# A change to a kernel

A Trainium2 kernel in raw Bass. Each change is traced through the code before it is run; then its result is given, and at the end why.

## The inputs

From the reference program:

~~~python
kernel_name = 'mk_decoder_postln_d1_seqx_r4_b943f8'
~~~

The reference program's inputs, by name, type and shape:

~~~text
x: float32 [32, 128, 256]
ctx_1024: float32 [32, 128, 256]
L0_attn_Wq: float32 [256, 256]
L0_attn_bq: float32 [256]
L0_attn_Wk: float32 [256, 256]
L0_attn_bk: float32 [256]
L0_attn_Wv: float32 [256, 256]
L0_attn_bv: float32 [256]
L0_attn_Wo: float32 [256, 256]
L0_attn_bo: float32 [256]
L0_attn_orf: float32 [64, 16]
L0_xattn_Wk: float32 [16, 16]
L0_xattn_Wq: float32 [16, 16]
L0_xattn_Wv: float32 [16, 16]
L0_ffn_w_gate: float32 [1024, 256]
L0_ffn_w_up: float32 [1024, 256]
L0_ffn_w_down: float32 [256, 1024]
~~~

## The kernel

This version passes the check below. Parts that the changes do not touch are left out, as marked.

~~~python
from contextlib import ExitStack
import concourse.bass as bass
from concourse import mybir
F32 = mybir.dt.float32
F16 = mybir.dt.float16
BF16 = mybir.dt.bfloat16
ACT = mybir.ActivationFunctionType
ALU = mybir.AluOpType
AX = mybir.AxisListType.X
P = 128
H = 16
D = 256
DK = D // H
M = 64
F = 1024
PAIRS = H // 2
DV = DK + 1
# ... lines 18 to 21 left out
MAGIC = 1.5 * 2.0 ** 23
# ... lines 23 to 25 left out
def decoder_kernel(nc: bass.Bass, x, ctx_in, Wq, bq, Wk, bk, Wv, bv, Wo, bo, orf,
                   xWk, xWq, xWv, w_gate, w_up, w_down, out):
    TILES = x.shape[0]
    assert x.shape == (TILES, P, D) and w_gate.shape == (F, D) and orf.shape == (M, DK)
    with ExitStack() as stack:
        def sb(name, shape, dt=F32):
            return stack.enter_context(nc.sbuf_tensor(name, shape, dt))
        def bank(name):
            return stack.enter_context(nc.psum_tensor(name, [P, 512], F32))
        def sem(name):
            return stack.enter_context(nc.semaphore(name))
        idf = sb("idf", [P, P])
        idh = sb("idh", [P, P], F16)
        idb = sb("idb", [P, P], BF16)
        mask8 = sb("mask8", [P, 8])
        mask2 = sb("mask2", [P, 2])
        maskhi = sb("maskhi", [P, 2])
        kvmask = sb("kvmask", [P, PAIRS, 2, DV])
        epsc = sb("epsc", [P, P])
        onesf = sb("onesf", [P, P])
        lneps = sb("lneps", [P, 1])
        nmagic = sb("nmagic", [P, 1])
        mhalf = sb("mhalf", [P, 1])
        mone = sb("mone", [P, 1])
        wq_hi = sb("wq_hi", [P, 2, 3 * D], F16)
        wq_lo = sb("wq_lo", [P, 2, 3 * D], F16)
        woT = sb("woT", [P, 2, D])
        bqkv = sb("bqkv", [P, 3 * D])
        bob = sb("bob", [P, D])
        orfp = sb("orfp", [P, 2, M], F16)
        gblk = sb("gblk", [P, 8, DK])
        wvp = sb("wvp", [P, 2, DK], F16)
        gateT = sb("gateT", [P, 2, F], BF16)
        upT = sb("upT", [P, 2, F], BF16)
        downT = sb("downT", [P, 8, D], BF16)
        wmean = sb("wmean", [P, 3])
# ... lines 62 to 65 left out
        wld = sb("wld", [P, 4, 2, D])
# ... lines 67 to 81 left out
        xs = sb("xs", [P, 2, D])
        xr = sb("xr", [P, 2, D])
        xpk = sb("xpk", [P, 2, D], F16)
        xT = sb("xT", [P, 4, P], F16)
        qk = sb("qk", [P, 2 * H, DK])
        vv = sb("vv", [P, 2, H, 32])
        qk2 = sb("qk2", [P, 2 * H, DK])
        qk2h = sb("qk2h", [P, 2 * H, DK // 2])
        nrm = sb("nrm", [P, H, 2])
        pkA = sb("pkA", [P, H, 4, 32], F16)
        pkAT = sb("pkAT", [P, H, P], F16)
        phq = sb("phq", [P, 2, PAIRS, P])
        phk = sb("phk", [P, H, M + 1])
        vsum = sb("vsum", [P, 4])
        kvT = sb("kvT", [P, 4, M])
        kvm = sb("kvm", [P, PAIRS, 2, DV])
        rden = sb("rden", [P, H])
        att = sb("att", [P, H, DK])
        attT = sb("attT", [P, 2, P])
        xb = sb("xb", [P, 2, D])
        x1 = sb("x1", [P, 2, D])
        cs = sb("cs", [P, 2, D])
        x1T = sb("x1T", [P, 2, P])
        pkT = sb("pkT", [P, H, 4, DK], F16)
        pkC = sb("pkC", [P, H, 4, DK], F16)
        tT = sb("tT", [P, PAIRS, P], F16)
        cT = sb("cT", [P, 2, PAIRS, P], F16)
        ctxv = sb("ctxv", [P, 2, H, 32])
        negm = sb("negm", [P, 2, 64], F16)
        pT = sb("pT", [P, 2, 2, 4, P])
        oxT = sb("oxT", [P, 4, P])
        rsum = sb("rsum", [P, H])
        ox = sb("ox", [P, H, DK])
        x2 = sb("x2", [P, 2, D])
# ... lines 116 to 121 left out
        xm = sb("xm", [P, 2, D])
        xq = sb("xq", [P, 2, D], BF16)
# ... lines 124 to 129 left out
        hcl = sb("hcl", [P, 1])
        hrec = sb("hrec", [P, 1])
        hqs = sb("hqs", [P, 2])
        sdown = sb("sdown", [P, 2])
        hm = sb("hm", [P, 2, 512])
        hq = sb("hq", [P, 2, 512], BF16)
        hqT = sb("hqT", [P, 8, P], BF16)
        ot = sb("ot", [P, 2, D])
        y = [sb(f"y{n}", [P, 2, D]) for n in "123"]
        st = [sb(f"st{n}", [P, 6]) for n in "123"]
        mv = [sb(f"mv{n}", [P, 2, 2]) for n in "123"]
# ... lines 141 to 147 stand in the diff
        at_u1 = pb[0][:, :]
        at_st0a = pb[0][:, :]
        at_phk1 = pb[1][:, :]
        at_s1b = pb[1][:, :]
        at_mT = pb[1][:, 0:64]
        at_st1b = pb[1][:, :]
        at_s0b = pb[2][:, :]
        at_g1 = pb[2][:, :]
        at_wo = pb[2][:, 0:256]
        at_phk0 = pb[3][:, :]
        at_xq = pb[3][:, 0:128]
# ... lines 159 to 165 left out
        at_num = pb[4][:, 0:H * DV]
# ... lines 167 to 174 left out
        at_qk = pb[7][:, :]
        at_x1T = pb[7][:, 0:256]
        at_st0b = pb[7][:, :]
        prep_bank = (pb[0], pb[2])
        qk_pairs = qk[:, :, :].rearrange("p (c h) d -> p c (h d)", h=2)
        w_in, orf_in, xw_in, b_in = (sem(n) for n in ("w_in", "orf_in", "xw_in", "b_in"))
        ffn_in = [sem(f"ffn_in{n}") for n in range(3)]
        ids, masks, zeroed = sem("ids"), sem("masks"), sem("zeroed")
        wsums, wmeans, scales, ternary, ffn_ps, ffn_out = (
            sem(n) for n in ("wsums", "wmeans", "scales", "ternary", "ffn_ps", "ffn_out"))
        rep, prep, prep_ps, prep_ev = sem("rep"), sem("prep"), sem("prep_ps"), sem("prep_ev")
# ... lines 186 to 195 stand in the diff
        def wait_moved(eng, name, t, par, off=0):
            if not isinstance(t, int) or t + off >= 0:
                eng.wait_ge(moved[name][(par + off) % 2], (t + off - (par + off) % 2) * 8 + 16)
        def wait(eng, name, t, off=0):
            v = t + off + 1
            if isinstance(v, int):
# ... lines 202 to 211 stand in the diff
        def landed(eng, semaphores, t, par):
            eng.wait_ge(semaphores[par], t * 8 - par * 8 + 16)
        def go(step, i, par, lag):
            t = i - lag
            if not isinstance(t, int) or 0 <= t < TILES:
                step(t, (par + lag) % 2)
        def run(eng, iteration, lags=LAGS, first=FIRST, between={}):
            for i in range(first):
                iteration(i, i % 2)
                for prepare in between.get(i, ()):
                    prepare()
            with eng.Fori(first, TILES - 1, 2) as i:
# ... lines 224 to 229 left out
        def _(sp):
            for n, w in enumerate((Wq, Wk, Wv, Wo)):
                sp.dma_start(wld[:, n, :, :], w.rearrange("(o p) i -> p o i", p=P)).then_inc(w_in, 16)
            for n, b in enumerate((bq, bk, bv)):
                sp.dma_start(bqkv[:, n * D:(n + 1) * D],
                             b.rearrange("(a n) -> a n", a=1).to_broadcast([P, D])).then_inc(b_in, 16)
            sp.dma_start(bob[:, :], bo.rearrange("(a n) -> a n", a=1).to_broadcast([P, D])).then_inc(b_in, 16)
            def load_x(t, par):
                wait(sp, "xlo", t, -2)
                sp.dma_start(xs[:, par, :], x[t]).then_inc(x_in[par], 16)
# ... lines 240 to 242 left out
            def load_c(t, par):
                wait(sp, "clo", t, -2)
                sp.dma_start(cs[:, par, :], ctx_in[t]).then_inc(c_in[par], 16)
            def store(t, par):
                wait(sp, "ot", t)
                sp.dma_start(out[t], ot[:, par, :]).then_inc(stored[par], 16)
            def transpose(o, i, name, par):
                sp.dma_start_transpose(o, i).then_inc(moved[name][par], 16)
# ... lines 251 to 253 left out
            def kT(t, par):
                wait_ahead(sp, t, ("lo", 0), ("nlo", 0), ("phk1", -1))
                transpose(pkAT[:, PAIRS:H, :], pkA[:, PAIRS:H, :, :].rearrange("p c r d -> p (c r d)"), "kT", par)
            def cT_(t, par):
                wait_ahead(sp, t, ("clo", 0))
                transpose(cT[:, par, :, :], pkC[:, :, :, :].rearrange("p h r d -> p (h r d)"), "cT", par)
            def tT_(t, par):
                wait_ahead(sp, t, ("tlo", 0), ("st1", -1))
                transpose(tT[:, :, :], pkT[:, :, :, :].rearrange("p h r d -> p (h r d)"), "tT", par)
            def hqT_(t, par):
                wait_ahead(sp, t, ("hq0", 0))
                transpose(hqT[:, :, :], hq[:, :, :].rearrange("p n f -> p (n f)"), "hqT", par)
# ... lines 266 to 276 left out
            for par in range(2):
                sp.wait_ge(stored[par], 16 * TILES // 2)
        @block.gpsimd
        def _(pool):
            g = nc.gpsimd
            eye = dict(compare_op=ALU.not_equal, fill=1.0, base=0, pattern=[[-1, P]], channel_multiplier=1)
            for m in (idf, idh, idb):
                g.memset(m[:, :], 0.0).then_inc(zeroed, 1)
            g.memset(mask8[:, :], 1.0).then_inc(zeroed, 1)
            g.memset(kvmask[:, :, :, :], 1.0).then_inc(zeroed, 1)
            g.memset(pkT[:, :, :, :], 0.0).then_inc(zeroed, 1)
            g.memset(pkC[:, :, :, :], 0.0).then_inc(zeroed, 1)
            g.memset(ctxv[:, :, :, :], 0.0).then_inc(zeroed, 1)
            g.memset(negm[:, :, :], 0.0).then_inc(zeroed, 1)
            g.memset(epsc[:, :], PHI_EPS).then_inc(zeroed, 1)
            g.memset(onesf[:, :], 1.0).then_inc(zeroed, 1)
            g.memset(mhalf[:, :], -0.5).then_inc(zeroed, 1)
            g.memset(mone[:, :], -1.0).then_inc(zeroed, 1)
            g.memset(lneps[:, :], LN_EPS).then_inc(zeroed, 1)
            g.memset(nmagic[:, :], -MAGIC).then_inc(zeroed, 1)
            g.memset(pkA[:, :, :, :], 0.0).then_inc(zeroed, 1)
            g.memset(phk[:, :, M:M + 1], PHI_EPS).then_inc(zeroed, 1)
            g.memset(vv[:, :, :, :], 0.0).then_inc(zeroed, 1)
            pool.wait_ge(zeroed, 18)
            for m in (idf, idh, idb):
                g.affine_select(out=m[:, :], in_=m[:, :], **eye).then_inc(ids, 1)
            g.memset(ctxv[:, :, :, DK:DV], 1.0).then_inc(masks, 1)
            g.memset(vv[:, :, :, DK:DV], 1.0).then_inc(masks, 1)
            g.affine_select(out=mask8[:, :], in_=mask8[:, :], compare_op=ALU.is_ge, fill=0.0, base=0,
                            pattern=[[-DK, 8]], channel_multiplier=1).then_inc(masks, 1)
            g.affine_select(out=kvmask[:, :, :, :], in_=kvmask[:, :, :, :], compare_op=ALU.is_ge, fill=0.0, base=0,
                            pattern=[[0, PAIRS], [-64, 2], [0, DV]], channel_multiplier=1).then_inc(masks, 1)
            for par in range(2):
                hot = pkC[:, par:H:2, 2, :]
                g.affine_select(out=hot, in_=hot, compare_op=ALU.not_equal, fill=1.0, base=0,
                                pattern=[[1, PAIRS], [-1, DK]], channel_multiplier=0).then_inc(masks, 1)
            pool.wait_ge(masks, 6)
            g.affine_select(out=mask8[:, :], in_=mask8[:, :], compare_op=ALU.is_ge, fill=0.0, base=DK - 1,
                            pattern=[[DK, 8]], channel_multiplier=-1).then_inc(masks, 1)
            g.affine_select(out=kvmask[:, :, :, :], in_=kvmask[:, :, :, :], compare_op=ALU.is_ge, fill=0.0, base=63,
                            pattern=[[0, PAIRS], [64, 2], [0, DV]], channel_multiplier=-1).then_inc(masks, 1)
# ... lines 318 to 327 stand in the diff
            def xb_(t, par):
                landed(pool, r_in, t, par)
                g.tensor_tensor(xb[:, par, :], xr[:, par, :], bob[:, :], ALU.add).then_inc(done["xb"], 1)
            def nf(t, par):
                wait(pool, "sq", t)
                g.tensor_tensor(qk2h[:, :, :], qk2[:, :, 0:DK // 2], qk2[:, :, DK // 2:DK], ALU.add).then_inc(
                    done["nf"], 1)
            def lo(t, par):
                wait(pool, "hi", t)
                g.tensor_tensor(pkA[:, :, 1, :], qk_pairs, pkA[:, :, 0, :], ALU.subtract).then_inc(done["lo"], 1)
            def ya2(t, par):
                wait(pool, "oxn", t)
                g.tensor_tensor(y[1][:, par, :], ox[:, :, :].rearrange("p h d -> p (h d)"), x1[:, par, :],
                                ALU.add).then_inc(done["ya2"], 1)
            def rstd(n, t, par):
                g.tensor_tensor(ve[n - 1][:, :], mv[n - 1][:, par, 1:2], lneps[:, :], ALU.add).then_inc(
                    done[f"ve{n}"], 1)
                g.tensor_tensor(nm[n - 1][:, :], mv[n - 1][:, par, 0:1], mone[:, :], ALU.mult).then_inc(
# ... lines 346 to 397 stand in the diff
                go(chi, i, par, 4)
                go(nf, i, par, 1)
                go(clo, i, par, 4)
            run(pool, iteration)
        @block.scalar
        def _(act):
            sc = nc.scalar
            act.dma_start(orf_ld[:, :], orf).then_inc(orf_in, 16)
            for n, w in enumerate((xWq, xWk, xWv)):
                act.dma_start(xw_ld[:, n, :], w).then_inc(xw_in, 16)
            act.wait_ge(x_in[0], 16)
# ... lines 409 to 413 left out
            def copy(o, i, name, scale=1.0):
                sc.activation(o, i, ACT.Copy, scale=scale).then_inc(done[name], 1)
            for n in range(4):
                act.wait_ge(prep_ps, n + 1)
                src = pb[n][:, :].rearrange("p (c o) -> p c o", c=2)
                if n < 3:
                    sc.activation(wq_hi[:, :, n * D:(n + 1) * D], src, ACT.Copy, scale=WSCALE).then_inc(prep_ev, 1)
                else:
                    sc.activation(woT[:, :, :], src, ACT.Copy).then_inc(prep_ev, 1)
            def evacuate_ffn(halves):
                for n in halves:
                    act.wait_ge(ffn_ps, n + 1)
                    src = prep_bank[n % 2][:, :].bitcast(BF16)
                    if n < 4:
                        sc.activation((gateT, upT)[n // 2][:, n % 2, :], src, ACT.Copy).then_inc(ffn_out, 1)
                    else:
                        k = 4 * (n - 4)
                        sc.activation(downT[:, k:k + 4, :], src.rearrange("p (c o) -> p c o", c=4),
                                      ACT.Copy).then_inc(ffn_out, 1)
            def evacuate_gate():
                evacuate_ffn((0, 1))
            def evacuate_rest():
                evacuate_ffn((2, 3, 4, 5))
            def xT_(t, par):
                wait(act, "xTp", t)
                copy(xT[:, :, :], at_xT.bitcast(F16).rearrange("p (c t) -> p c t", c=4), "xT")
            def sq(t, par):
                wait(act, "qk", t)
                sc.activation(qk2[:, :, :], qk[:, :, :], ACT.Square).then_inc(done["sq"], 1)
            def hi(t, par):
# ... lines 444 to 465 stand in the diff
                wait(act, "phq0", t)
                features(phq[:, par, 0:4, :], at_phq0, "ephq0")
            def ephq1(t, par):
                wait(act, "phq1", t)
                features(phq[:, par, 4:8, :], at_phq1, "ephq1")
            def ephk0(t, par):
                wait(act, "phk0", t)
                features(phk[:, 0:PAIRS, 0:M], at_phk0, "ephk0", PAIRS)
            def ephk1(t, par):
                wait(act, "phk1", t)
                features(phk[:, PAIRS:H, 0:M], at_phk1, "ephk1", PAIRS)
            def aT(t, par):
                wait(act, "aTp", t)
                copy(attT[:, :, :], at_aT.rearrange("p (c t) -> p c t", c=2), "aT")
            def x1T_(t, par):
                wait(act, "x1Tp", t)
                copy(x1T[:, :, :], at_x1T.rearrange("p (c t) -> p c t", c=2), "x1T")
            def thi(t, par):
                wait(act, "tm", t)
                copy(pkT[:, :, 0:4:3, :],
                     at_t.rearrange("p (h d) -> p h d", h=H).unsqueeze(2).to_broadcast([P, H, 2, DK]), "thi")
            def vh(t, par):
                wait(act, "vhp", t)
                copy(ctxv[:, par, :, 0:DK], at_vh.rearrange("p (h d) -> p h d", h=H), "vh", 1.0 / WSCALE)
            def mT(t, par):
                wait(act, "mTp", t)
                for p in (0, 64):
                    last = sc.activation(tT[p + 32:p + 48, :, :],
                                         at_mT.bitcast(F16)[p + 32:p + 48, :].unsqueeze(1).to_broadcast(
                                             [DK, PAIRS, P]), ACT.Copy)
                last.then_inc(done["mT"], 1)
            def softmax_exp(grp, even, odd, name):
                sc.activation(pT[:, grp, 0, :, :], even.rearrange("p (c t) -> p c t", c=4), ACT.Exp, scale=0.25)
                sc.activation(pT[:, grp, 1, :, :], odd.rearrange("p (c t) -> p c t", c=4), ACT.Exp,
                              scale=0.25).then_inc(done[name], 1)
            def p0(t, par):
                wait(act, "st0", t)
                softmax_exp(0, at_st0a, at_st0b, "p0")
            def p1(t, par):
                wait(act, "st1", t)
                softmax_exp(1, at_st1a, at_st1b, "p1")
            def oxT_(t, par):
                wait(act, "pv1", t)
                copy(oxT[:, :, :], at_pv.rearrange("p (c t) -> p c t", c=4), "oxT")
# ... lines 510 to 512 left out
            def th0(t, par):
                wait(act, "g0", t)
                wait(act, "sg", t)
                sc.activation(th[:, 0, :], at_g0, ACT.Tanh, scale=sgate[:, par:par + 1]).then_inc(done["th0"], 1)
            def th1(t, par):
                wait(act, "g1", t)
                sc.activation(th[:, 1, :], at_g1, ACT.Tanh, scale=sgate[:, par:par + 1]).then_inc(done["th1"], 1)
            def hm0(t, par):
                sc.activation(hm[:, 0, :], hh[:, 0, :], ACT.Copy, bias=MAGIC,
                              scale=hqs[:, par:par + 1]).then_inc(done["hm0"], 1)
            def hm1(t, par):
                wait(act, "hs", t)
                sc.activation(hm[:, 1, :], hh[:, 1, :], ACT.Copy, bias=MAGIC,
                              scale=hqs[:, par:par + 1]).then_inc(done["hm1"], 1)
            def iteration(i, par):
                go(hi, i, par, 2)
                go(hm1, i, par, 9)
                go(ephk0, i, par, 3)
                go(hm0, i, par, 9)
                go(oxT_, i, par, 7)
                go(ephk1, i, par, 3)
                go(xqT_, i, par, 8)
# ... lines 535 to 541 stand in the diff
                go(x1T_, i, par, 5)
# ... lines 543 to 550 stand in the diff
            run(act, iteration, between={1: (evacuate_gate,), 2: (evacuate_rest,)})
        @block.vector
        def _(dve):
            v = nc.vector
            dve.wait_ge(orf_in, 16)
            v.tensor_copy(orf_rep[:, :, :], orf_ld[:, :].unsqueeze(1).to_broadcast([M, 6, DK])).then_inc(rep, 1)
            dve.wait_ge(xw_in, 48)
            v.tensor_copy(xwq_rep[:, :, :], xw_ld[:, 0, :].unsqueeze(1).to_broadcast([DK, 8, DK])).then_inc(rep, 1)
            v.tensor_copy(xwv_rep[:, :, :], xw_ld[:, 2, :].unsqueeze(1).to_broadcast([DK, 8, DK])).then_inc(rep, 1)
            dve.wait_ge(masks, 8)
            v.tensor_reduce(mask2[:, :], mask8[:, :].rearrange("p (s h) -> p h s", h=2), AX, ALU.add).then_inc(prep, 1)
            v.tensor_reduce(maskhi[:, :], mask8[:, :].rearrange("p (j s) -> p j s", j=2)[:, :, 0:4:3], AX,
                            ALU.add).then_inc(prep, 1)
            dve.wait_ge(prep, 2)
            for n in range(3):
                dve.wait_ge(prep_ev, n + 1)
                cols = slice(n * D, (n + 1) * D)
                v.scalar_tensor_tensor(wq_lo[:, :, cols], pb[n][:, :].rearrange("p (c o) -> p c o", c=2), WSCALE,
                                       wq_hi[:, :, cols], ALU.mult, ALU.subtract).then_inc(rep, 1)
            dve.wait_ge(prep_ps, 5)
            v.tensor_tensor(orf_blk[:, :, :], pb[4][0:96, 0:M].unsqueeze(1).to_broadcast([96, 2, M]),
                            mask2[0:96, :].unsqueeze(2).to_broadcast([96, 2, M]), ALU.mult).then_inc(prep, 1)
# ... lines 573 to 578 left out
            v.tensor_scalar(orfp[96:P, :, :], mask2[96:P, :].unsqueeze(2).to_broadcast([32, 2, M]), -0.25, None,
                            ALU.mult).then_inc(prep, 1)
            v.tensor_tensor(gblk[:, :, :], pb[4][:, 64:64 + DK].unsqueeze(1).to_broadcast([P, 8, DK]),
                            mask8[:, :].unsqueeze(2).to_broadcast([P, 8, DK]), ALU.mult).then_inc(prep, 1)
            wvT = pb[4][:, 96:96 + DK]
            v.tensor_scalar(wv_hi[:, :], wvT, WSCALE, None, ALU.mult).then_inc(prep, 1)
            dve.wait_ge(prep, 9)
            v.scalar_tensor_tensor(wv_lo[:, :], wvT, WSCALE, wv_hi[:, :], ALU.mult, ALU.subtract).then_inc(prep, 1)
            dve.wait_ge(prep, 10)
            v.tensor_tensor(wv_a[:, :, :], wv_hi[:, :].unsqueeze(1).to_broadcast([P, 2, DK]),
                            maskhi[:, :].unsqueeze(2).to_broadcast([P, 2, DK]), ALU.mult).then_inc(prep, 1)
            v.tensor_tensor(wv_b[:, :, :], wv_lo[:, :].unsqueeze(1).to_broadcast([P, 2, DK]),
                            mask8[:, 1:8:4].unsqueeze(2).to_broadcast([P, 2, DK]), ALU.mult).then_inc(prep, 1)
            dve.wait_ge(prep, 12)
            v.tensor_tensor(wvp[:, :, :], wv_a[:, :, :], wv_b[:, :, :], ALU.add).then_inc(prep, 1)
            for n in range(3):
                dve.wait_ge(ffn_in[n], 16)
                v.tensor_reduce(wsum[:, n:n + 1], ffn_ld[:, n, :], AX, ALU.add,
                                apply_absolute_value=True).then_inc(wsums, 1)
            def ffn_scales():
                dve.wait_ge(wmeans, 1)
                v.tensor_scalar(wmean[:, :], prep_bank[0][:, 0:3], 1.0 / (F * D), QUANT_FLOOR, ALU.mult,
# ... lines 601 to 603 left out
                v.tensor_scalar(cgate[:, :], wmean[:, 0:1], 0.5, None, ALU.mult).then_inc(scales, 1)
                v.tensor_scalar(cprod[:, :], wmean[:, 0:1], wmean[:, 1:2], 0.5,
                                ALU.mult, ALU.mult).then_inc(scales, 1)
                v.tensor_scalar(cdown[:, :], wmean[:, 2:3], 1.0 / LEVELS, None, ALU.mult).then_inc(scales, 1)
                dve.wait_ge(scales, 5)
            def quantise(n):
                if n:
                    dve.wait_ge(ternary, 3 * n)
                v.tensor_scalar(ffn_t[:, :], ffn_ld[:, n, :], wscale[:, n:n + 1], MAGIC,
                                ALU.mult, ALU.add).then_inc(ternary, 1)
                dve.wait_ge(ternary, 3 * n + 1)
                v.tensor_scalar(ffn_ld[:, n, :], ffn_t[:, :], -MAGIC, 1.0, ALU.add, ALU.min).then_inc(ternary, 1)
# ... lines 616 to 624 left out
            def qk_(t, par):
                wait(dve, "qkm", t)
                wait(dve, "lo", t, -1)
                v.scalar_tensor_tensor(qk[:, :, :].rearrange("p h d -> p (h d)"), at_qk, 1.0 / WSCALE,
                                       bqkv[:, 0:2 * D], ALU.mult, ALU.add).then_inc(done["qk"], 1)
            def v_(t, par):
                wait(dve, "vm", t)
                v.scalar_tensor_tensor(vv[:, par, :, 0:DK], at_v.rearrange("p (h d) -> p h d", h=H), 1.0 / WSCALE,
                                       bqkv[:, 2 * D:3 * D].rearrange("p (h d) -> p h d", h=H),
                                       ALU.mult, ALU.add).then_inc(done["v"], 1)
            norm_hi, norm_lo = (pkA[:, :, 3, :].rearrange("p c (h e) -> p c h e", h=2)[:, :, :, e] for e in range(2))
            def nr(t, par):
                wait(dve, "nf", t)
                v.tensor_reduce(nrm[:, :, :], qk2h[:, :, :].rearrange("p (c h) d -> p c h d", h=2), AX,
                                ALU.add).then_inc(done["nr"], 1)
# ... lines 640 to 648 left out
            def vsm(t, par):
                wait(dve, "kvs", t)
                v.tensor_copy(vsum[:, :], at_k[:, :, M]).then_inc(done["vsm"], 1)
            def kve(t, par):
                wait(dve, "vsm", t)
                v.tensor_tensor(kvT[:, :, :], at_k[:, :, 0:M], vsum[:, :].unsqueeze(2).to_broadcast([P, 4, M]),
                                ALU.add).then_inc(done["kve"], 1)
            def kvm_(t, par):
                wait(dve, "kvp", t)
                v.tensor_tensor(kvm[:, :, :, :],
                                at_kv.rearrange("p (c e) -> p c e", e=32)[:, :, 0:DV].unsqueeze(2).to_broadcast(
                                    [P, PAIRS, 2, DV]), kvmask[:, :, :, :], ALU.mult).then_inc(done["kvm"], 1)
            heads = at_num.rearrange("p (h d) -> p h d", h=H)
            def rd(t, par):
                wait(dve, "nump", t)
                v.reciprocal(rden[:, :], heads[:, :, DK]).then_inc(done["rd"], 1)
            def at(t, par):
                wait(dve, "rd", t)
                v.tensor_tensor(att[:, :, :], heads[:, :, 0:DK],
                                rden[:, :].unsqueeze(2).to_broadcast([P, H, DK]), ALU.mult).then_inc(done["at"], 1)
# ... lines 669 to 672 left out
            def y1(t, par):
                layernorm_stats(1, t, par)
            def y2(t, par):
                wait(dve, "ya2", t)
                layernorm_stats(2, t, par)
            def y3(t, par):
                wait(dve, "ad3", t)
                layernorm_stats(3, t, par)
            def ad1(t, par):
                wait(dve, "wo", t)
                wait(dve, "xb", t)
                v.tensor_tensor(y[0][:, par, :], at_wo, xb[:, par, :], ALU.add).then_inc(done["ad1"], 1)
            def tlo(t, par):
                wait(dve, "thi", t)
                v.tensor_tensor(pkT[:, :, 1, :], at_t.rearrange("p (h d) -> p h d", h=H), pkT[:, :, 0, :],
                                ALU.subtract).then_inc(done["tlo"], 1)
# ... lines 689 to 693 left out
            def m0(t, par):
                wait(dve, "s0", t)
                maxima(0, at_s0a, at_s0b, "m0")
            def m1(t, par):
                wait(dve, "s1", t)
                maxima(1, at_s1a, at_s1b, "m1")
            o4 = at_ox.rearrange("p (h d) -> p h d", h=H)
            def rx(t, par):
                wait(dve, "oxp", t)
                v.reciprocal(rsum[:, :], o4[:, :, DK]).then_inc(done["rx"], 1)
            def oxn(t, par):
                wait(dve, "rx", t)
                v.tensor_tensor(ox[:, :, :], o4[:, :, 0:DK],
                                rsum[:, :].unsqueeze(2).to_broadcast([P, H, DK]), ALU.mult).then_inc(done["oxn"], 1)
            def am(t, par):
                wait(dve, "x2", t)
                v.tensor_reduce(amax[:, :], x2[:, par, :], AX, ALU.max, apply_absolute_value=True).then_inc(
                    done["am"], 1)
            def ac(t, par):
                wait(dve, "am", t)
                v.tensor_scalar(acl[:, :], amax[:, :], QUANT_FLOOR, 1.0 / LEVELS, ALU.max, ALU.mult).then_inc(
                    done["ac"], 1)
            def ar(t, par):
                wait(dve, "ac", t)
                v.reciprocal(arec[:, :], acl[:, :]).then_inc(done["ar"], 1)
            def sg(t, par):
                v.tensor_scalar(sgate[:, par:par + 1], acl[:, :], cgate[:, :], None, ALU.mult)
                v.tensor_scalar(sprod[:, par:par + 1], acl[:, :], cprod[:, :], acl[:, :], ALU.mult,
                                ALU.mult).then_inc(done["sg"], 1)
            def qnt(t, par):
                wait(dve, "ar", t)
                v.tensor_scalar(xm[:, par, :], x2[:, par, :], arec[:, :], MAGIC, ALU.mult, ALU.add).then_inc(
                    done["qnt"], 1)
            def glu(n, gate):
                v.scalar_tensor_tensor(g1[:, n, :], th[:, n, :], 1.0, gate, ALU.add, ALU.mult).then_inc(
                    done[f"gl{n}"], 1)
            def hidden(n, up):
                v.tensor_tensor(hh[:, n, :], g1[:, n, :], up, ALU.mult).then_inc(done[f"hu{n}"], 1)
# ... lines 732 to 757 left out
            def hc(t, par):
                wait(dve, "hx", t)
                v.tensor_scalar(hcl[:, :], hmax[:, :], sprod[:, par:par + 1], QUANT_FLOOR, ALU.mult,
# ... lines 761 to 764 left out
            def sd(t, par):
                v.tensor_scalar(sdown[:, par:par + 1], hcl[:, :], cdown[:, :], None, ALU.mult).then_inc(done["sd"], 1)
            def hs(t, par):
                wait(dve, "hr", t)
                v.tensor_scalar(hqs[:, par:par + 1], hrec[:, :], sprod[:, par:par + 1], LEVELS, ALU.mult,
                                ALU.mult).then_inc(done["hs"], 1)
            def ad3(t, par):
                wait(dve, "dn", t)
                wait(dve, "sd", t)
                v.scalar_tensor_tensor(y[2][:, par, :], at_dn, sdown[:, par:par + 1], x2[:, par, :],
                                       ALU.mult, ALU.add).then_inc(done["ad3"], 1)
            def iteration(i, par):
                go(nlo, i, par, 2)
                go(rd, i, par, 4)
                go(y3, i, par, 10)
                go(sd, i, par, 9)
                go(sg, i, par, 8)
                go(y1, i, par, 5)
                go(at, i, par, 4)
                go(m0, i, par, 6)
                go(qk_, i, par, 1)
                go(rx, i, par, 7)
                go(oxn, i, par, 7)
                go(m1, i, par, 6)
                go(gl0, i, par, 8)
                go(vsm, i, par, 3)
                go(y2, i, par, 7)
                go(kve, i, par, 3)
# ... lines 793 to 798 left out
                go(ad3, i, par, 9)
                go(tlo, i, par, 5)
                go(hh1, i, par, 8)
                go(ad1, i, par, 4)
                go(hx, i, par, 8)
                go(am, i, par, 7)
                go(hc, i, par, 8)
                go(nr, i, par, 1)
                go(ac, i, par, 7)
                go(hr, i, par, 8)
                go(nhi, i, par, 1)
                go(ar, i, par, 7)
                go(hs, i, par, 8)
                go(qnt, i, par, 7)
            run(dve, iteration, between={0: (quantise_gate,), 1: (quantise_rest,)})
        @block.tensor
        def _(pe):
# ... lines 816 to 818 left out
            for n in range(4):
                for c in range(2):
                    for o in range(2):
                        last = T.transpose(pb[n][:, c * D + o * P:c * D + (o + 1) * P],
# ... lines 823 to 834 left out
            def ffn_means():
                pe.wait_ge(wsums, 3)
                T.matmul(prep_bank[0][:, 0:3], onesf[:, :], wsum[:, :], start=True, stop=True).then_inc(wmeans, 1)
            def transpose_ffn(halves):
                for n in halves:
# ... lines 840 to 843 left out
                    for k in range(8):
                        if n < 4:
                            src = ffn_q[:, n // 2, k * D + (n % 2) * P:k * D + (n % 2 + 1) * P]
# ... lines 847 to 857 left out
            def xTp(t, par):
                wait(pe, "xlo", t)
                wait(pe, "ad3", t, -9)
                dst = at_xT.bitcast(F16)
                for k in range(4):
                    last = T.transpose(dst[:, k * P:(k + 1) * P], xpk[:, k // 2, (k % 2) * P:(k % 2 + 1) * P],
                                       idh[:, :])
                last.then_inc(done["xTp"], 1)
# ... lines 866 to 872 left out
            def qkm(t, par):
                wait(pe, "xT", t)
                project(at_qk, slice(0, 2 * D), "qkm")
            def vm(t, par):
                wait(pe, "vh", t, -5)
                wait(pe, "ephq0", t, -2)
                wait(pe, "v", t, -1)
                project(at_v, slice(2 * D, 3 * D), "vm")
# ... lines 881 to 895 left out
            def phk0(t, par):
                wait_moved(pe, "kT", t, par)
                wait(pe, "p1", t, -4)
# ... lines 899 to 902 left out
            def kvs(t, par):
                wait(pe, "ephk1", t)
                wait(pe, "oxn", t, -4)
                for h in range(H):
# ... lines 907 to 909 left out
                last.then_inc(done["kvs"], 1)
            def kvp(t, par):
                wait(pe, "kve", t)
# ... lines 913 to 916 left out
                last.then_inc(done["kvp"], 1)
            def nump(t, par):
                wait(pe, "kvm", t)
                T.matmul(at_num, epsc[:, :], kvm[:, :, :, :].rearrange("p c h d -> p (c h d)"), start=True, stop=False)
                for k in range(PAIRS):
                    last = T.matmul(at_num[:, 2 * DV * k:2 * DV * (k + 1)], phq[:, par, k, :],
                                    kvm[:, k, :, :].rearrange("p h d -> p (h d)"), start=False, stop=(k == PAIRS - 1))
                last.then_inc(done["nump"], 1)
            def aTp(t, par):
                wait(pe, "at", t)
# ... lines 927 to 930 left out
                last.then_inc(done["aTp"], 1)
            def wo(t, par):
                wait(pe, "aT", t)
# ... lines 934 to 936 left out
                last.then_inc(done["wo"], 1)
            def x1Tp(t, par):
                wait(pe, "x1", t)
                wait(pe, "qk", t, 4)
                for k in range(2):
                    last = T.transpose(at_x1T[:, k * P:(k + 1) * P], x1[:, par, k * P:(k + 1) * P], idf[:, :])
                last.then_inc(done["x1Tp"], 1)
            def tm(t, par):
                wait(pe, "x1T", t)
                wait(pe, "kve", t, 2)
                for k in range(2):
                    last = T.matmul(at_t[:, k * P:(k + 1) * P], x1T[:, k, :],
                                    gblk[:, :, :].rearrange("p b d -> p (b d)"), start=True, stop=True)
                last.then_inc(done["tm"], 1)
            def vhp(t, par):
                wait(pe, "ephq0", t, 3)
                for k in range(PAIRS):
                    last = T.matmul(at_vh[:, 32 * k:32 * k + 32], cT[:, par, k, :],
                                    wvp[:, :, :].rearrange("p j e -> p (j e)"), start=True, stop=True)
                last.then_inc(done["vhp"], 1)
            def s0(t, par):
                wait_moved(pe, "tT", t, par)
                wait_moved(pe, "cT", t, par)
                wait(pe, "ad1", t, 1)
                for k in range(4):
                    T.matmul(at_s0a[:, k * P:(k + 1) * P], tT[0:64, k, :], cT[0:64, par, k, :], start=True, stop=True)
                    last = T.matmul(at_s0b[:, k * P:(k + 1) * P], tT[64:128, k, :], cT[64:128, par, k, :],
                                    start=True, stop=True)
                last.then_inc(done["s0"], 1)
            def s1(t, par):
                wait(pe, "ephk1", t, 3)
                wait(pe, "at", t, 2)
                for k in range(4):
                    T.matmul(at_s1a[:, k * P:(k + 1) * P], tT[0:64, 4 + k, :], cT[0:64, par, 4 + k, :],
                             start=True, stop=True)
                    last = T.matmul(at_s1b[:, k * P:(k + 1) * P], tT[64:128, 4 + k, :], cT[64:128, par, 4 + k, :],
                                    start=True, stop=True)
                last.then_inc(done["s1"], 1)
            def mTp(t, par):
                wait(pe, "m1", t)
                T.transpose(at_mT.bitcast(F16), negm[:, :, :].rearrange("p e h -> p (e h)"),
                            idh[:, :]).then_inc(done["mTp"], 1)
            def st0(t, par):
                wait(pe, "mT", t)
                wait(pe, "hu1", t, -2)
                for k in range(4):
                    T.matmul(at_st0a[:, k * P:(k + 1) * P], cT[0:64, par, k, :], tT[0:64, k, :], start=True, stop=True)
                    last = T.matmul(at_st0b[:, k * P:(k + 1) * P], cT[64:128, par, k, :], tT[64:128, k, :],
                                    start=True, stop=True)
                last.then_inc(done["st0"], 1)
            def st1(t, par):
                wait(pe, "v", t, 5)
                for k in range(4):
                    T.matmul(at_st1a[:, k * P:(k + 1) * P], cT[0:64, par, 4 + k, :], tT[0:64, 4 + k, :],
                             start=True, stop=True)
                    last = T.matmul(at_st1b[:, k * P:(k + 1) * P], cT[64:128, par, 4 + k, :], tT[64:128, 4 + k, :],
                                    start=True, stop=True)
                last.then_inc(done["st1"], 1)
# ... lines 995 to 1002 left out
            def pv0(t, par):
                wait(pe, "p0", t)
                wait(pe, "tlo", t, 1)
                weigh(0, par, "pv0")
            def pv1(t, par):
                wait(pe, "p1", t)
                wait(pe, "pv0", t)
                weigh(1, par, "pv1")
            def oxp(t, par):
                wait(pe, "oxT", t)
                for q in range(4):
                    last = T.transpose(at_ox[:, q * P:(q + 1) * P], oxT[:, q, :], idf[:, :])
                last.then_inc(done["oxp"], 1)
            def xqTp(t, par):
                wait(pe, "xqf", t)
                wait(pe, "ephk0", t, 5)
                dst = at_xq.bitcast(BF16)
                for k in range(2):
                    last = T.transpose(dst[:, k * P:(k + 1) * P], xq[:, par, k * P:(k + 1) * P], idb[:, :])
# ... lines 1022 to 1026 left out
            def g0(t, par):
                wait(pe, "xqT", t)
                wait(pe, "m0", t, 2)
# ... lines 1030 to 1032 left out
            def u0(t, par):
                wait(pe, "m1", t, 2)
# ... lines 1035 to 1038 left out
            def dn(t, par):
                wait_moved(pe, "hqT", t, par)
                wait(pe, "aT", t, 5)
                for k in range(8):
                    last = T.matmul(at_dn, hqT[:, k, :], downT[:, k, :], start=(k == 0), stop=(k == 7))
                last.then_inc(done["dn"], 1)
            def iteration(i, par):
                go(pv0, i, par, 7)
                go(phk0, i, par, 3)
                go(pv1, i, par, 7)
                go(phk1, i, par, 3)
                go(phq1, i, par, 3)
                go(s0, i, par, 6)
                go(qkm, i, par, 1)
                go(xqTp, i, par, 8)
                go(oxp, i, par, 7)
                go(s1, i, par, 6)
                go(g0, i, par, 8)
                go(phq0, i, par, 3)
                go(kvs, i, par, 3)
                go(aTp, i, par, 4)
                go(g1_, i, par, 8)
                go(vhp, i, par, 6)
                go(u0, i, par, 8)
                go(x1Tp, i, par, 5)
                go(mTp, i, par, 6)
                go(u1, i, par, 8)
                go(dn, i, par, 9)
                go(vm, i, par, 1)
                go(tm, i, par, 5)
                go(kvp, i, par, 3)
                go(wo, i, par, 4)
                go(st0, i, par, 6)
                go(xTp, i, par, 0)
                go(st1, i, par, 6)
                go(nump, i, par, 3)
# ... lines 1075 to 1093 left out
~~~

## The check

Each version is built for the chip and then run in the instruction-level simulator with its race detector on. The run must end, and the outputs must be finite and agree with the reference within bounds. A version can fail by a data race, a semaphore race, a deadlock, NaN or inf, wrong values, a read of memory that it has not written, or a refusal by the build. The simulator fills memory that was never written with NaN and refuses most reads of bytes that still belong to an earlier tile.

## Change 1, to the kernel above

~~~diff
--- before.py
+++ after.py
@@ -141,7 +141,6 @@
         ve = [sb(f"ve{n}", [P, 1]) for n in "123"]
         rs = [sb(f"rs{n}", [P, 1]) for n in "123"]
         nm = [sb(f"nm{n}", [P, 1]) for n in "123"]
-        nmr = [sb(f"nmr{n}", [P, 1]) for n in "123"]
         pb = [bank(f"bank{i}") for i in range(8)]
         at_s0a = pb[0][:, :]
         at_g0 = pb[0][:, :]
@@ -186,10 +185,10 @@
         x_in, r_in, c_in, stored = ([sem(f"{n}{i}") for i in range(2)] for n in ("x_in", "r_in", "c_in", "stored"))
         done = {name: sem("s_" + name) for name in (
             "xhi xlo xb xTp xT qkm vm qk v sq nf nr nhi nlo hi lo phq0 phq1 ephq0 ephq1 phk0 phk1 ephk0 "
-            "ephk1 kvs vsm kve kvp kvm nump rd at aTp aT wo ad1 y1 rs1 x1 chi clo vhp vh x1Tp x1T tm "
-            "thi tlo s0 s1 m0 m1 mTp mT st0 st1 p0 p1 pv0 pv1 oxT oxp rx oxn ya2 y2 rs2 x2 am ac ar sg "
+            "ephk1 kvs vsm kve kvp kvm nump rd at aTp aT wo ad1 y1 x1 chi clo vhp vh x1Tp x1T tm "
+            "thi tlo s0 s1 m0 m1 mTp mT st0 st1 p0 p1 pv0 pv1 oxT oxp rx oxn ya2 y2 x2 am ac ar sg "
             "qnt xqf xqTp xqT g0 u0 g1 u1 th0 th1 gl0 hu0 hh0 gl1 hu1 hh1 hx hc hr sd hs hm0 hm1 hq0 "
-            "hq1 dn ad3 y3 rs3 ot "
+            "hq1 dn ad3 y3 ot "
             "stats1 stats2 stats3 ve1 ve2 ve3 nm1 nm2 nm3 pw1 pw2 pw3"
         ).split()}
         moved = {name: [sem(f"s_{name}{i}") for i in range(2)] for name in ("qT", "kT", "cT", "tT", "hqT")}
@@ -202,10 +201,14 @@
                 v = min(v, TILES)
             if not isinstance(v, int) or v > 0:
                 eng.wait_ge(done[name], v)
-        def wait_ahead(eng, t, *producers):
+        def wait_ahead(eng, t, *producers, queues=()):
             counts = [t + off + 1 for _, off in producers]
             counts = [v if isinstance(v, int) else eng.to_reg(v) for v in counts]
+            bytes_in = [v if isinstance(v, int) else eng.to_reg(v) for _, v in queues]
             eng.wait_ge(ids, 3)
+            for (semaphore, _), v in zip(queues, bytes_in):
+                if not isinstance(v, int) or v > 0:
+                    eng.wait_ge(semaphore, v)
             for (name, _), v in zip(producers, counts):
                 if not isinstance(v, int) or v > 0:
                     eng.wait_ge(done[name], v)
@@ -318,10 +321,8 @@
             pool.wait_ge(masks, 8)
             pool.wait_ge(b_in, 64)
             def xhi(t, par):
-                landed(pool, x_in, t, par)
-                wait(pool, "xTp", t, -1)
-                g.tensor_tensor(xpk[:, 0, :], xs[:, par, :], onesf[:, 0:1].to_broadcast([P, D]),
-                                ALU.mult).then_inc(done["xhi"], 1)
+                wait_ahead(pool, t, ("xTp", -1), queues=((x_in[par], t * 8 - par * 8 + 16),))
+                g.tensor_scalar(xpk[:, 0, :], xs[:, par, :], 1.0, 0.0, ALU.mult, ALU.add).then_inc(done["xhi"], 1)
             def xlo(t, par):
                 wait(pool, "xhi", t)
                 g.tensor_tensor(xpk[:, 1, :], xs[:, par, :], xpk[:, 0, :], ALU.subtract).then_inc(done["xlo"], 1)
@@ -346,52 +347,60 @@
                     done[f"nm{n}"], 1)
                 wait(pool, f"ve{n}", t)
                 g.tensor_tensor(rs[n - 1][:, :], ve[n - 1][:, :], mhalf[:, :], ALU.pow).then_inc(done[f"pw{n}"], 1)
-                wait(pool, f"nm{n}", t)
-                wait(pool, f"pw{n}", t)
-                g.tensor_tensor(nmr[n - 1][:, :], nm[n - 1][:, :], rs[n - 1][:, :], ALU.mult).then_inc(
-                    done[f"rs{n}"], 1)
+            def layernorm_apply(n, par, o, name):
+                g.tensor_scalar(o, y[n - 1][:, par, :], nm[n - 1][:, :], rs[n - 1][:, :], ALU.add,
+                                ALU.mult).then_inc(done[name], 1)
             def rs1(t, par):
                 wait(pool, "y1", t)
                 rstd(1, t, par)
+            def x1_(t, par):
+                wait_ahead(pool, t, ("pw1", 0), ("nm1", 0), ("ya2", -2))
+                layernorm_apply(1, par, x1[:, par, :], "x1")
             def rs2(t, par):
                 wait(pool, "y2", t)
                 rstd(2, t, par)
+            def x2_(t, par):
+                wait_ahead(pool, t, ("pw2", 0), ("nm2", 0), ("ad3", -2))
+                layernorm_apply(2, par, x2[:, par, :], "x2")
             def rs3(t, par):
                 wait(pool, "y3", t)
-                wait(pool, "ot", t, -1)
                 rstd(3, t, par)
+            def ot_(t, par):
+                earlier = t * 8 - par * 8
+                wait_ahead(pool, t, ("pw3", 0), ("nm3", 0), queues=((stored[par], earlier),))
+                layernorm_apply(3, par, ot[:, par, :], "ot")
             def chi(t, par):
-                landed(pool, c_in, t, par)
-                wait_moved(pool, "cT", t, par, -1)
+                before = (par - 1) % 2
+                wait_ahead(pool, t, queues=((c_in[par], t * 8 - par * 8 + 16),
+                                            (moved["cT"][before], (t - 1 - before) * 8 + 16)))
                 c3 = cs[:, par, :].rearrange("p (h d) -> p h d", h=H)
-                g.tensor_tensor(pkC[:, :, 0:2, :], c3.unsqueeze(2).to_broadcast([P, H, 2, DK]),
-                                onesf[:, 0:1].unsqueeze(2).unsqueeze(3).to_broadcast([P, H, 2, DK]),
-                                ALU.mult).then_inc(done["chi"], 1)
+                g.tensor_scalar(pkC[:, :, 0:2, :], c3.unsqueeze(2).to_broadcast([P, H, 2, DK]), 1.0, 0.0,
+                                ALU.mult, ALU.add).then_inc(done["chi"], 1)
             def clo(t, par):
                 wait(pool, "chi", t)
                 c3 = cs[:, par, :].rearrange("p (h d) -> p h d", h=H)
                 g.tensor_tensor(pkC[:, :, 3, :], c3, pkC[:, :, 0, :], ALU.subtract).then_inc(done["clo"], 1)
             def xqf(t, par):
-                wait(pool, "qnt", t)
-                g.tensor_tensor(xq[:, par, :], xm[:, par, :], nmagic[:, :].to_broadcast([P, D]),
-                                ALU.add).then_inc(done["xqf"], 1)
+                wait_ahead(pool, t, ("qnt", 0))
+                g.tensor_scalar(xq[:, par, :], xm[:, par, :], 1.0, -MAGIC, ALU.mult, ALU.add).then_inc(done["xqf"], 1)
             def hq0(t, par):
-                wait(pool, "hm0", t)
-                g.tensor_tensor(hq[:, 0, :], hm[:, 0, :], nmagic[:, :].to_broadcast([P, 512]),
-                                ALU.add).then_inc(done["hq0"], 1)
+                wait_ahead(pool, t, ("hm0", 0))
+                g.tensor_scalar(hq[:, 0, :], hm[:, 0, :], 1.0, -MAGIC, ALU.mult, ALU.add).then_inc(done["hq0"], 1)
             def hq1(t, par):
-                wait(pool, "hm1", t)
-                g.tensor_tensor(hq[:, 1, :], hm[:, 1, :], nmagic[:, :].to_broadcast([P, 512]),
-                                ALU.add).then_inc(done["hq1"], 1)
+                wait_ahead(pool, t, ("hm1", 0))
+                g.tensor_scalar(hq[:, 1, :], hm[:, 1, :], 1.0, -MAGIC, ALU.mult, ALU.add).then_inc(done["hq1"], 1)
             def iteration(i, par):
                 go(xqf, i, par, 8)
                 go(lo, i, par, 2)
                 go(hq1, i, par, 9)
                 go(hq0, i, par, 9)
                 go(rs1, i, par, 5)
+                go(x1_, i, par, 5)
                 go(ya2, i, par, 7)
                 go(rs3, i, par, 10)
+                go(ot_, i, par, 10)
                 go(rs2, i, par, 7)
+                go(x2_, i, par, 7)
                 go(xhi, i, par, 0)
                 go(xlo, i, par, 0)
                 go(xb_, i, par, 4)
@@ -444,22 +453,6 @@
                 wait_moved(act, "qT", t, par, -1)
                 wait_moved(act, "kT", t, par, -1)
                 copy(pkA[:, :, 0:3:2, :], qk_pairs.unsqueeze(2).to_broadcast([P, H, 2, 32]), "hi")
-            def layernorm_apply(n, par, o, name):
-                sc.activation(o, y[n - 1][:, par, :], ACT.Identity, bias=nmr[n - 1][:, :],
-                              scale=rs[n - 1][:, :]).then_inc(done[name], 1)
-            def x1_(t, par):
-                wait(act, "rs1", t)
-                wait(act, "ya2", t, -2)
-                layernorm_apply(1, par, x1[:, par, :], "x1")
-            def x2_(t, par):
-                wait(act, "rs2", t)
-                wait(act, "ad3", t, -2)
-                layernorm_apply(2, par, x2[:, par, :], "x2")
-            def ot_(t, par):
-                wait(act, "rs3", t)
-                if not isinstance(t, int) or t >= 2:
-                    landed(act, stored, t - 2, par)
-                layernorm_apply(3, par, ot[:, par, :], "ot")
             def features(o, i, name, parts=4):
                 sc.activation(o, i.rearrange("p (c t) -> p c t", c=parts), ACT.Exp, scale=0.5).then_inc(done[name], 1)
             def ephq0(t, par):
@@ -535,7 +528,6 @@
                 go(ephq1, i, par, 3)
                 go(th0, i, par, 8)
                 go(ephq0, i, par, 3)
-                go(x1_, i, par, 5)
                 go(th1, i, par, 8)
                 go(aT, i, par, 4)
                 go(vh, i, par, 6)
@@ -543,8 +535,6 @@
                 go(mT, i, par, 6)
                 go(sq, i, par, 1)
                 go(thi, i, par, 5)
-                go(ot_, i, par, 10)
-                go(x2_, i, par, 7)
                 go(p0, i, par, 6)
                 go(p1, i, par, 6)
                 go(xT_, i, par, 0)
~~~

### Trace

**Step 1. The diff, hunk by hunk.**
- `nmr` (three [P,1] SBUF tensors) goes.
- Semaphores `rs1`, `rs2`, `rs3` leave `done`; `pw`, `nm`, `x1`, `x2`, `ot` stay.
- `wait_ahead` gains `queues`, pairs of raw semaphore and threshold.
- `xhi` becomes a Pool `tensor_scalar` by 1.0 plus 0.0.
- `rstd` ends at `pw`. `layernorm_apply` moves from ACT to Pool, reading `y`, `nm`, `rs`. `rs3` loses `wait(pool, "ot", t, -1)`.
- `x1_`, `x2_`, `ot_` enter Pool's iteration.
- `chi`, `xqf`, `hq0`, `hq1` become `tensor_scalar`, with waits rewritten.
- ACT loses those three steps and their waits.

**Step 2. Thresholds in `queues`.** `xhi` waits for `t * 8 - par * 8 + 16`: tiles 0 and 1 give 16, tile 2 gives 32, the same as `landed`. For `chi`, t=0 has par 0 and `before` 1, so (0-1-1)*8+16 = 0 and is skipped. At t=1, `before` is 0 and the threshold is 16, cT of tile 0. At t=6, `before` is 1: (6-1-1)*8+16 = 48, three moves of odd tiles 1, 3, 5. For `ot_`, `earlier` is 0 at t=0 and t=1, 16 at t=2, and 32 at t=4: store t-2 has landed. `store(t)` needs `ot` of t, so no later store can fill that count. The `wait_ge(ids, 3)` on Pool is met by its own setup instructions.

**Step 3. Arithmetic and operands.** The old form is y*rs + (-mean*rs). The new one is (y + nm)*rs with `nm` = mean * -1, equal up to rounding. Both pointer scalars are fp32 [P,1]. `xm*1.0 + (-MAGIC)` equals the old add. Everything on Pool is in SBUF. The `pkC` output has the same three free dimensions as before. `zeroed` still counts 18, since `nmagic` is still set.

**Step 4. Reads after writes on Pool.** Do `rs` and `nm` reach `layernorm_apply` complete? `wait_ahead(pool, t, ("pw1", 0), ("nm1", 0), ("ya2", -2))` waits for both completion counts, as do `x2_` and `ot_`. `ya2` reads `x1` with only `wait(pool, "oxn", t)`. `oxn` follows x1Tp, x1T, tm, tT, s0 and the rest, and `x1Tp` waits for `x1`. Ordered.

**Step 5. Scratch reused after removed waits.** Could `rs3(t+1)` overwrite `nm3` or `rs[2]` under `ot_(t)`? Both run on Pool over the same partitions, so on the chip each core does its share in order, as the Trainium skill's "GPSIMD Engine Reference" states. Between them Pool also waits for its own `xhi`, issued after `ot_`, as long as `xhi` still runs. For n=1, x1(t) precedes x1Tp(t), then wo(t+1) later in that PE iteration, ad1(t+1), y1(t+1). For n=2, am(t) waits `x2`, and y2(t+1) follows on DVE.

**Step 6. `y`, `x1`, `x2`, `ot` by parity.** ad3(t+2) overwrites the half of `y[2]` that ot_(t) reads. Pool runs ot_(t) in iteration t+10 and hq1, hq0(t+2) in t+11. hqT waits `hq0`, dn waits hqT, ad3 waits `dn`: ordered through Pool now, where ACT's `hm` did it before. mv3 has the same chain. `x2_(t)` waits ad3(t-2), the last reader. `x1_(t)` follows y1(t), hence wo(t), issued after x1Tp(t-1); ya2(t-2) is named. `ot` waits for its store.

**Step 7. Knowledge of ACT that PE and DVE lose.** Waiting on `x1` used to tell PE that ephq0(i-3) and earlier ACT work was over. After `x1Tp` come mTp, u1, dn. `dn` waits `aT` of t+5, which stands later in ACT's order than the old `x1_`. mTp writes bank 1, whose ephk1 reader `s1` names. u1's waits are left out; bank 0 also needs DVE's gl0, which the old `x1` wait did not supply. x1Tp's bank 7 has `qk` named and p0 of the previous tile covered by pv0, in the printed aliases.
DVE lost ACT progress at `am`. The next `qk_` writes over `qk`, read by hi: `wait(dve, "lo", t, -1)` covers hi and the earlier sq. negm, att and kvm follow PE waits.

**Step 8. Knowledge that ACT and Pool lose.** p0(t) writes `pT` over pv0, pv1(t-1): st0(t) stands after them on PE. sq(t) writes `qk2` over nf(t-1): qk(t) waits lo(t-1), after that nf on Pool. hm1(t) writes `hm` over hq1(t-1): hs(t) on DVE follows ad3(t-1), which followed hqT. thi over the tT transpose: tm(t) follows s0(t-1), which waited for it. hq over hqT(t-1): hm1(t) carries the same chain. xq over xqTp(t-2): qnt(t) is late enough through the DVE order.

**Step 9. Can Pool stall in a cycle?** In iteration i, x2_(i-7) waits ad3(i-9), which DVE runs in the same i. Pool then still owes xhi(i), xlo(i), xb(i-4), chi(i-4), nf(i-1), clo(i-4). DVE's nr stands after ad3, and ACT's steps before aT need no late Pool work.
hqT is issued by SP, so could SP sit on clo(i-4) first? SP's order is left out. `tT_` waits tlo(i-5), behind ad3(i-9) on DVE, so hqT must already precede tT_ on SP. cT_ waits only `clo`, and its overwrite of st1's operand needs tT_'s `("st1", -1)` ahead of it if it runs at lag 4. That puts cT_ after hqT; at lag 5 its clo is already done. The place of load_x, waiting xlo(t-2), is not printed and remains open.

**Step 10. Ends and registers.** In the tail t is an int and offsets are zero or negative, so no count exceeds TILES. Pool takes more `to_reg` values inside the loop; the limit is not printed, and SP already does this with many waits.

**Step 11. Weighing.** No printed line shows a wrong value. The riskiest new access is Pool's `ot_` reading `y[2]`, `nm3` and `rs[2]` with the `ot` wait gone; for `y[2]` the hq0, hqT, dn, ad3 chain closes it. A leftover risk is a hang through SP's unseen order, or the builder's registers. The forecast is a pass.

Verdict before the run: it passes the check (chance of passing: 80 in 100).

### Result

The version deadlocked.

~~~text
DeadlockException: Deadlock detected!
simulate(): machine quiescent with 21 timeline(s) still parked — deadlock:
  core 0 I-150: parked on SemWait { wait: SyncWait { sync_type: semaphore, id: 174, ant_name: Some("s_tlo"), wait_mode: sem_ge_imm, wait_value: Some(3), wait_reg: None }, receive_overhead_ns: 0 }
  core 0 I-1706: parked on SemWait { wait: SyncWait { sync_type: semaphore, id: 170, ant_name: Some("s_x1Tp"), wait_mode: sem_ge_imm, wait_value: Some(3), wait_reg: None }, receive_overhead_ns: 8 }
  core 0 I-2557: parked on SemWait { wait: SyncWait { sync_type: semaphore, id: 191, ant_name: Some("s_ya2"), wait_mode: sem_ge_imm, wait_value: Some(1), wait_reg: None }, receive_overhead_ns: 7 }
[cut]
~~~

## Why change 1 failed

Another version passed the same check. Against the failing version:

~~~diff
--- before.py
+++ after.py
@@ -44,7 +44,6 @@
         epsc = sb("epsc", [P, P])
         onesf = sb("onesf", [P, P])
         lneps = sb("lneps", [P, 1])
-        nmagic = sb("nmagic", [P, 1])
         mhalf = sb("mhalf", [P, 1])
         mone = sb("mone", [P, 1])
         wq_hi = sb("wq_hi", [P, 2, 3 * D], F16)
@@ -296,11 +295,10 @@
             g.memset(mhalf[:, :], -0.5).then_inc(zeroed, 1)
             g.memset(mone[:, :], -1.0).then_inc(zeroed, 1)
             g.memset(lneps[:, :], LN_EPS).then_inc(zeroed, 1)
-            g.memset(nmagic[:, :], -MAGIC).then_inc(zeroed, 1)
             g.memset(pkA[:, :, :, :], 0.0).then_inc(zeroed, 1)
             g.memset(phk[:, :, M:M + 1], PHI_EPS).then_inc(zeroed, 1)
             g.memset(vv[:, :, :, :], 0.0).then_inc(zeroed, 1)
-            pool.wait_ge(zeroed, 18)
+            pool.wait_ge(zeroed, 17)
             for m in (idf, idh, idb):
                 g.affine_select(out=m[:, :], in_=m[:, :], **eye).then_inc(ids, 1)
             g.memset(ctxv[:, :, :, DK:DV], 1.0).then_inc(masks, 1)
@@ -352,18 +350,21 @@
                                 ALU.mult).then_inc(done[name], 1)
             def rs1(t, par):
                 wait(pool, "y1", t)
+                wait(pool, "x1", t, -1)
                 rstd(1, t, par)
             def x1_(t, par):
                 wait_ahead(pool, t, ("pw1", 0), ("nm1", 0), ("ya2", -2))
                 layernorm_apply(1, par, x1[:, par, :], "x1")
             def rs2(t, par):
                 wait(pool, "y2", t)
+                wait(pool, "x2", t, -1)
                 rstd(2, t, par)
             def x2_(t, par):
                 wait_ahead(pool, t, ("pw2", 0), ("nm2", 0), ("ad3", -2))
                 layernorm_apply(2, par, x2[:, par, :], "x2")
             def rs3(t, par):
                 wait(pool, "y3", t)
+                wait(pool, "ot", t, -1)
                 rstd(3, t, par)
             def ot_(t, par):
                 earlier = t * 8 - par * 8
@@ -395,8 +396,8 @@
                 go(hq1, i, par, 9)
                 go(hq0, i, par, 9)
                 go(rs1, i, par, 5)
+                go(ya2, i, par, 7)
                 go(x1_, i, par, 5)
-                go(ya2, i, par, 7)
                 go(rs3, i, par, 10)
                 go(ot_, i, par, 10)
                 go(rs2, i, par, 7)
~~~

Pool waits for a count that only its own later instruction raises. In iteration i the failing order is `go(x1_, i, par, 5)` and then `go(ya2, i, par, 7)`. `x1_` carries `("ya2", -2)`. For t = i - 5 the threshold is t - 2 + 1 = i - 6, and only `ya2` of tile i - 7, in the same iteration, brings the count there.

At i = 5 and 6 the threshold is 0 or less and is skipped. At i = 7, tile 2 needs `ya2` at 1 while tile 0's `ya2` stands behind it. The printed `s_ya2` wait, value 1, has a number after ACT's, so it is DVE's in `y2` of tile 0, which lacks the same increment; Pool's own wait is not among the printed lines. The other two printed waits are downstream as well: `x1Tp` of tile 2 lacks `x1`, so `s_x1Tp` never reaches 3, then `tlo` never reaches 3.

The last hunk puts `ya2` before `x1_`, so the increment precedes the wait. This cures the hang. Its own wait, `oxn` of tile 0, needs nothing from tile 2's `x1`, because PE issues `oxp` before `x1Tp`, ACT issues `oxT_` before `x1T_`, and DVE issues `oxn` before `tlo`, which needs tile 2's `x1`. The added `x1`, `x2`, `ot` waits and the `nmagic` removal do not bear on the hang.

The rule comes from the code's issue order and the PSUM page's strict FIFO for GpSimdE queues. A chip would hang as well (not run).

In the kernel before change 1 the same wait stood on ACT, and Pool was free to reach `ya2`.

The trace in hindsight. Step 6 met the fatal wait: "ya2(t-2) is named" is true as an ordering of the overwrite of `x1`, but it left unasked whether the named increment could still arrive. Producer and waiter were by then on one engine, and the printed Pool iteration puts `ya2` second. Putting i = 7 into both lags shows it: `x1_` of tile 2 against `ya2` of tile 0.

Step 9 asked the right question but tested only `x2_`, for which `ad3` is on DVE. It skipped `x1_`, the first moved step in the list. Its tally of what PE needs from Pool also omits `x1Tp`, which waits for `x1` of tile i - 5 before `dn`. Step 11 then placed the leftover hang risk in SP's order, while the cycle lay wholly in printed lines.

The threshold arithmetic of step 2 recounts correctly: 16, 32, 48, and stores at 16 and 32. Step 4's ordering of `ya2` after `x1` also holds.

To carry over. When a step moves to another engine, check each wait it brings against that engine's own list: if the producer is now on the same queue, substitute the lags at the first unskipped trip and see whether the increment comes before the wait.
